# A change to a kernel

A Trainium2 kernel in raw Bass. Each change is traced through the code before it is run; then its result is given, and at the end why.

## The inputs

From the reference program:

~~~python
kernel_name = 'mk_seq_postln_d1_jaxref_r4_444ed0'
_drawn_inputs = setup_inputs
def setup_inputs(seed: int=0):
    np.random.seed(seed)
    _w = jnp.asarray
    def _L0_attn_setup():
        import jax, jax.numpy as jnp
        import numpy as np
        STAGES = 3
        CAUSAL = True
        def sine_positional_encoding(T, D, dtype=jnp.float32):
            pos = jnp.arange(T, dtype=dtype)[:, None]
            i = jnp.arange(D)[None, :]
            angle = pos / jnp.power(jnp.asarray(10000.0, dtype), (2 * (i // 2)).astype(dtype) / D)
            return jnp.where(i % 2 == 0, jnp.sin(angle), jnp.cos(angle))
        key = jax.random.key(seed)
        kX, kWp, kbp, kWf, kbf = jax.random.split(key, 5)
        B, T, D = (4, 1024, 256)
        X = jax.random.normal(kX, (B, T, D), dtype=jnp.float32)
        Wp = jax.random.normal(kWp, (D, (STAGES + 1) * D), dtype=jnp.float32) / np.sqrt(D)
        bp = jnp.zeros(((STAGES + 1) * D,), dtype=jnp.float32)
        Wf = jax.random.normal(kWf, (D, STAGES * D), dtype=jnp.float32) / np.sqrt(D)
        bf = jnp.zeros((STAGES * D,), dtype=jnp.float32)
        return {'X': X, 'Wp': Wp, 'bp': bp, 'Wf': Wf, 'bf': bf}
    _L0_attn_in = _L0_attn_setup()
    def _L0_ffn_setup():
        import jax, jax.numpy as jnp
        import numpy as np
        DIM = 256
        HIDDEN = 768
        SCALE = 1.0 / 127.0
        def _dequant(w_int, dtype):
            return w_int.astype(dtype) * jnp.asarray(SCALE, dtype)
        key = jax.random.key(seed)
        k_x, k_g, k_u, k_d = jax.random.split(key, 4)
        x = jax.random.normal(k_x, (4, 512, DIM), dtype=jnp.float32)
        w_gate = jax.random.randint(k_g, (HIDDEN, DIM), -127, 128, dtype=jnp.int32)
        w_up = jax.random.randint(k_u, (HIDDEN, DIM), -127, 128, dtype=jnp.int32)
        w_down = jax.random.randint(k_d, (DIM, HIDDEN), -127, 128, dtype=jnp.int32)
        return {'x': x, 'w_gate': w_gate, 'w_up': w_up, 'w_down': w_down}
    _L0_ffn_in = _L0_ffn_setup()
    _d = {'L0_attn_X': _L0_attn_in['X'], 'L0_attn_Wp': _L0_attn_in['Wp'], 'L0_attn_bp': _L0_attn_in['bp'], 'L0_attn_Wf': _L0_attn_in['Wf'], 'L0_attn_bf': _L0_attn_in['bf'], 'L0_ffn_w_gate': _L0_ffn_in['w_gate'], 'L0_ffn_w_up': _L0_ffn_in['w_up'], 'L0_ffn_w_down': _L0_ffn_in['w_down']}
    _x0 = _d['L0_attn_X']
    _d['L0_attn_X'] = jax.random.normal(jax.random.fold_in(jax.random.key(seed), 1), (4, 2048, 256), dtype=_x0.dtype)
    del _x0
    return _d
def setup_inputs(seed=0):
    import zlib
    import numpy as np
    out = dict(_drawn_inputs(seed))
    spreads = {'L0_attn_bp': (0.0, 0.1), 'L0_attn_bf': (0.0, 0.1)}
    factors = {}
    for name, (base, spread) in spreads.items():
        noise = np.random.default_rng([zlib.crc32(name.encode()), seed]).standard_normal(out[name].shape)
        drawn = base * np.exp(spread * noise) if base else spread * noise
        out[name] = jnp.asarray(drawn.astype(out[name].dtype))
    for name, factor in factors.items():
        out[name] = (out[name] * factor).astype(out[name].dtype)
    return out
~~~

## The kernel

This version passes the check below. Parts that the changes do not touch are left out, as marked.

~~~python
from contextlib import ExitStack
import numpy as np
import concourse.bass as bass
from concourse import mybir
F32 = mybir.dt.float32
F16 = mybir.dt.float16
I32 = mybir.dt.int32
F32R = mybir.dt.float32r
ALU = mybir.AluOpType
ACT = mybir.ActivationFunctionType
P = 128
NB, T, D = 4, 2048, 256
NS = 3
NA = T // P
NG, CG = 4, 64
W = NB * CG
KEEP = 47
NF = P // 2
NU = NS * NG
NE = NA - 1
NQ, CQ = 8, 8
QW = CQ * NB
NSUB, CS = 4, 16
TSLOT = 3
XTS = 3
XSS = 4
PBK = 4
KT = D // P
NL = 2 * P
HID = 768
HM = HID // P
NTOK = NB * P
NSEG = 8
EPS = 1e-5
XS = 2.0 ** 10
HS = 2.0 ** -2
QS = 1.0 / 127.0
def program(nc, XT, X, WP, BP, WF, BFC, BFR, POSR, CM, CB, EF, EI, ONES, IDENT, WGT, WUT, WDT, OUT):
    fscr_ap = nc.dram_tensor("filter_rows", [NS * D, NL * 2], F16).ap()
    gate_ap = nc.dram_tensor("gates", [NS, NA, P, NG * W], F32).ap()
    with ExitStack() as ctx:
        def sb(name, shape, dt=F32, scope=ctx):
            return scope.enter_context(nc.sbuf_tensor(name, shape, dt))
        def sem(name):
            return ctx.enter_context(nc.semaphore(name))
        def turned(i):
            return i % 2
        def taps(m):
            return slice(0, P) if turned(m // 2) else slice(P - 1, NL - 1)
        bank = [ctx.enter_context(nc.psum_tensor(f"bank{i}", [P, 512], F32)) for i in range(8)]
        y = sb("y", [P, NG, NA, W])
        ones = sb("ones", [P, P])
# ... lines 53 to 59 left out
        rs = sb("rs", [P, 2, NB])
# ... lines 61 to 70 left out
            zz = sb("zz", [P, NB, D], F32, ffn)
            oo = sb("oo", [P, 2, NB, D], F32, ffn)
        ef = sb("ef", [P, NA, 2, P], F16)
        ei = sb("ei", [P, 2, T])
        wfx = sb("wfx", [P, NU, 2, CG])
        bfr = sb("bfr", [P, NS * D])
        prod = sb("prod", [P, 3, 2, W])
        xt = sb("xt", [P, XTS, KT, NB, P])
        with ExitStack() as ffn:
            ident = sb("ident", [P, P], F32, ffn)
            wi = sb("wi", [P, 2, HID], I32, ffn)
            xr = sb("xr", [P, 2, NB, D], F32, ffn)
            wq = sb("wq", [P, 3, 2 * HID], F16, ffn)
            xh = sb("xh", [P, 2, KT, NTOK], F16, ffn)
            xl = sb("xl", [P, 2, KT, NTOK], F16, ffn)
            x1 = sb("x1", [P, 2, NB, D], F32, ffn)
            x1n = sb("x1n", [P, 3, NB, D], F32, ffn)
        xs = sb("xs", [P, XSS, 2, KT, P], F32R)
        bp = sb("bp", [P, (NS + 1) * D])
        posr = sb("posr", [P, 2, 2, P])
        bfc = sb("bfc", [P, NS * D // P])
        cb = sb("cb", [P, 4])
        cm = sb("cm", [P, 2, 2, P])
        wf = sb("wf", [P, 2, NS * D])
        spare = sb("spare", [P, 512])
        yh0 = sb("yh0", [P, NA, W], F16)
        yl0 = sb("yl0", [P, NA, W], F16)
# ... lines 98 to 100 left out
        with nc.sbuf_tensor("wps", [P, 2, KT, (NS + 1) * D], F32R) as wps:
# ... lines 102 to 105 left out
        wg = wq[:, 0].rearrange("p (k h) -> p k h", k=KT)
        wu = wq[:, 1].rearrange("p (k h) -> p k h", k=KT)
        wd = wq[:, 2].rearrange("p (k h) -> p k h", k=HM)
        wp = toep[:, 0].rearrange("p c l -> p (c l)").bitcast(F32).rearrange("p (k e) -> p k e", k=KT)
        st = toep[:, 1:3].rearrange("p u c l -> p (u c l)").bitcast(F32).rearrange("p (n s g w) -> p n s g w", n=2, s=2, g=NG)
        frow = yl0[:].rearrange("p a w -> p (a w)")[:, 0:NS * D // P * NL * 2].rearrange("p (m l h) -> p m l h", h=2, l=NL)
        ftmp = yh1[:].rearrange("p a w -> p (a w)").bitcast(F32)[:, 0:NS * D]
        b_state, b_out, b_y, b_norm = bank[1], bank[4:6], bank[6], bank[7]
        b_proj = bank[2:6]
        b_t, b_g, b_u, b_d = (bank[0], bank[6]), (bank[7], bank[2]), (bank[3], bank[1]), (bank[4], bank[5])
        s_wf = sem("s_wf")
        wp_in = sem("wp_in")
        bp_in = sem("bp_in")
        s_tab = sem("s_tab")
        s_ones = sem("s_ones")
        s_cm = sem("s_cm")
        c_done = sem("c_done")
        f_done = sem("f_done")
        f_zero = sem("f_zero")
# ... lines 125 to 146 left out
        yh_ready = sem("yh_ready")
        yl_ready = sem("yl_ready")
        toep_done = sem("toep_done")
        toep_out = sem("toep_out")
        st_done = sem("st_done")
        mult_done = sem("mult_done")
        r_done = sem("r_done")
        z_done = sem("z_done")
        gated = sem("gated")
        id_in = sem("id_in")
        w_in = [sem(f"w_in{k}") for k in range(2)]
        w_cast = sem("w_cast")
        xr_in = [sem(f"xr_in{k}") for k in range(2)]
        x1_ready = sem("x1_ready")
        stats = sem("stats")
        mean_ready = sem("mean_ready")
        var_ready = sem("var_ready")
        neg_ready = sem("neg_ready")
        root_ready = sem("root_ready")
        rstd = sem("rstd")
        const_ready = sem("const_ready")
        x1n_ready = sem("x1n_ready")
        tr_done = sem("tr_done")
        xh_ready = sem("xh_ready")
        xl_ready = sem("xl_ready")
        g_done = sem("g_done")
        u_done = sem("u_done")
        sg_ready = sem("sg_ready")
        hf_ready = sem("hf_ready")
        hh_ready = sem("hh_ready")
        hl_ready = sem("hl_ready")
        d_done = sem("d_done")
# ... lines 179 to 184 left out
        NT = NA * NB
        c_bank = (bank[6], bank[7], bank[1])
        def scale(u):
            return scl[:, u % 3:u % 3 + 1].bitcast(F32)
        def unscale(u):
            return iscl[:, u % 3:u % 3 + 1].bitcast(F32)
        def slot(s):
            return (s - NSUB) % TSLOT
        def b_toep(u, q):
            return bank[2] if u and q % 2 else bank[0]
        def loads(s):
            return 16 * ((s - NSUB - 1) // TSLOT + 1)
        def staged(m):
            return 16 * (m // 2 + 1)
        def add_x(eng, k):
            eng.tensor_tensor(x1[:, k % 2].rearrange("p b (g c) -> p b g c", g=NG),
                              y[:, :, k, :].rearrange("p g (c b) -> p b g c", b=NB),
                              xr[:, k % 2].rearrange("p b (g c) -> p b g c", g=NG), ALU.add).then_inc(x1_ready, 1)
        def count1(k):
            return 3 if k == 0 else k * 2 + 2
        def count2(k):
            return k * 2 + 3 if k + 2 < NA else NA + k
        with nc.Block() as block:
            @block.sync
            def _(sp):
                def load_x(m):
                    sp.dma_start(xt[:, m % XTS], XT[:, :, m % NA]).then_inc(xt_in[m % XTS], 16)
                def load_filter(s):
                    u, j = s // NSUB, s % NSUB
                    i, g = u // NG, u % NG
                    src = bass.AP(tensor=fscr_ap.tensor, offset=(i * D + g * CG + j * CS) * (2 * NL),
                                  ap=[[2, P], [2 * NL, CS], [1, 2 * P]])
                    sp.dma_start(toep[:, slot(s)], src).then_inc(toep_in[slot(s)], 16)
                def load_piece(q):
                    src = bass.AP(tensor=fscr_ap.tensor, offset=q * CQ * (2 * NL), ap=[[2, P], [2 * NL, CQ], [1, 2 * P]])
                    sp.dma_start(toep[:, 0, q % 2 * CQ:(q % 2 + 1) * CQ], src).then_inc(piece_in[q % 2], 16)
                def load_gate(u, q):
                    sp.dma_start(gate[:, 4 * q:4 * q + 4], gate_ap[u // NG, 4 * q:4 * q + 4, :, u % NG * W:(u % NG + 1) * W]
                                 .rearrange("a p w -> p a w")).then_inc(gate_in[q], 16)
                def load_rows(k):
                    sp.dma_start(xr[:, k % 2], xview[:, k]).then_inc(xr_in[k % 2], 16)
                def load_weights(e):
                    sp.dma_start(wi[:, e % 2].rearrange("p (k h) -> p k h", k=w_src[e].shape[1]), w_src[e]).then_inc(
                        w_in[e % 2], 16)
# ... lines 229 to 235 left out
                for m in range(2 * NA):
# ... lines 237 to 253 left out
                    if p == 1 and a in (12, 14):
                        sp.wait_ge(toep_done, NQ - 1 + (a - 12) // 2)
                        load_piece(NQ + (a - 12) // 2)
                    sp.wait_ge(proj_used, NB * (m + 1))
# ... lines 258 to 268 left out
                sp.wait_ge(g_out[1], NA // 2 * 48)
                load_filter(NSUB + 2)
                load_gate(0, 3)
                for u in range(NU):
                    if u == NU - 2:
                        load_rows(0)
                        load_weights(0)
                        load_weights(1)
                        load_rows(1)
                        sp.dma_start(ident[:], IDENT).then_inc(id_in, 16)
                    for j in range(4):
                        s = NSUB * (u + 1) + j
                        if s + TSLOT < NU * NSUB:
                            sp.wait_ge(toep_done, 2 * s + 2)
                            load_filter(s + TSLOT)
                        if u < NU - 1:
                            if u < NU - NG:
                                sp.wait_ge(sq_done, NG * NSEG + u * NSEG + 2 * j + 2)
                            else:
                                sp.wait_ge(gated, u * NA + 4 * j + 4)
                            load_gate(u + 1, j)
                def store(k):
                    sp.wait_ge(oo_ready, k * NB + NB + 1)
                    sp.dma_start(oview[:, k], oo[:, k % 2]).then_inc(out_done[k % 2], 16)
                for e in range(2, 6):
                    sp.wait_ge(w_cast, e - 1)
                    load_weights(e)
                for k in range(3):
                    sp.wait_ge(x1_ready, k + 1)
                    load_rows(k + 2)
                for k in range(NA):
                    if k + 5 < NA:
                        sp.wait_ge(x1_ready, k + 4)
                        load_rows(k + 5)
                    store(k)
                sp.wait_ge(out_done[0], NA // 2 * 16)
                sp.wait_ge(out_done[1], NA // 2 * 16)
            @block.tensor
            def _(pe):
                def project(n):
                    p = n // NT
                    pe.wait_ge(x_lo, n + 1)
                    if n >= PBK:
                        pe.wait_ge(proj_used, n - PBK + 1)
                    for k in range(KT):
                        if n == 0:
                            pe.wait_ge(wp_lo, k + 1)
                        for q, (hx, hw) in enumerate(((0, 0), (0, 1), (1, 0))):
                            mm = pe.matmul(b_proj[n % PBK][:, :], xs[:, n % XSS, hx, k, :],
                                           wps[:, hw, k, p * 512:(p + 1) * 512],
                                           start=(k == 0 and q == 0), stop=(k == KT - 1 and q == 2))
                    mm.then_inc(proj_done, 1)
                def state(u, k):
                    n = u * NE + k
                    e0 = k if turned(u // NG) else NA - 1 - k
                    if k == 0:
                        pe.wait_ge(yl_ready, NQ * (u + 1))
                    if n >= 1:
                        pe.wait_ge(mult_done, n)
                    for q, (e, v) in enumerate(((0, yh), (0, yl), (1, yh))):
                        mm = pe.matmul(b_state[:, 0:W], ef[:, e0, e, :], v[u % 2][:, k, :],
                                       start=(k == 0 and q == 0), stop=(k == NE - 1 and q == 2), skip_group_check=True)
                    mm.then_inc(st_done, 1)
                def toeplitz(u, q, part):
                    m = u * NQ + q
                    s = u * NSUB + q // 2
                    if part == 0:
# ... lines 336 to 342 left out
                        if m >= 1:
                            pe.wait_ge(toep_out, m if m <= NQ else m - 1)
                    for c in range(part * CQ // 2, (part + 1) * CQ // 2):
                        lag = toep[:, slot(s) if u else 0, q % 2 * CQ + c, :].rearrange("p (t h) -> p h t", h=2)
# ... lines 347 to 351 left out
                    if part == 1:
                        mm.then_inc(toep_done, 1)
                def norm(u):
                    pe.wait_ge(sq_done, NG * NSEG if u < NG else NG * NSEG + (u - NG + 1) * NSEG)
                    pe.matmul(b_norm[:, 0:NSEG], ones[:], nrm[:, u % NG, :],
                              start=True, stop=True).then_inc(norm_done, 1)
                def readout(u, a):
                    n = u * NE + a - 1
                    e0 = NA - 1 - a if turned(u // NG) else a
                    if n >= 2:
                        pe.wait_ge(z_done, n - 1)
                    pe.wait_ge(mult_done, n + 1)
                    for h in range(2):
                        mm = pe.matmul(b_out[n % 2][:, 0:W], ei[:, h, e0 * P:(e0 + 1) * P], prod[:, n % 3, h, :],
                                       start=(h == 0), stop=(h == 1))
                    mm.then_inc(r_done, 1)
                def transposes(k):
                    pe.wait_ge(x1n_ready, k * NB + NB)
                    if k >= 1:
                        pe.wait_ge(xl_ready, k * KT)
                    for t in range(KT):
                        for b in range(NB):
                            mm = pe.transpose(b_t[t][:, b * P:(b + 1) * P], x1n[:, k % 3, b, t * P:(t + 1) * P], ident[:])
                        mm.then_inc(tr_done, 1)
                def ffn_up(k, m, wt, dst):
                    pe.wait_ge(xh_ready, k * KT + KT)
                    pe.wait_ge(xl_ready, k * KT + KT)
                    for t in range(KT):
                        for v in (xh, xl):
                            mm = pe.matmul(dst[:, :], wt[:, t, m * P:(m + 1) * P], v[:, k % 2, t, :],
                                           start=(t == 0 and v is xh), stop=(t == KT - 1 and v is xl))
                    return mm
                def gate_part(k, m):
                    if m >= 2 or k >= 1:
                        pe.wait_ge(sg_ready, k * HM + m - 1)
                    ffn_up(k, m, wg, b_g[m % 2]).then_inc(g_done, 1)
                def up_part(k, m):
                    if m >= 2 or k >= 1:
                        pe.wait_ge(hf_ready, k * HM + m - 1)
                    ffn_up(k, m, wu, b_u[m % 2]).then_inc(u_done, 1)
                def down(k):
                    pe.wait_ge(hh_ready, k * HM + HM)
                    pe.wait_ge(hl_ready, k * HM + HM)
                    pe.wait_ge(zz_ready, k * 2 + 1)
                    for b in range(NB):
                        for m in range(HM):
                            for h in (hh, hl):
                                mm = pe.matmul(b_d[b // 2][:, (b % 2) * D:(b % 2 + 1) * D],
                                               h[:, k % 2, m, b * P:(b + 1) * P], wd[:, m, :],
                                               start=(m == 0 and h is hh), stop=(m == HM - 1 and h is hl))
                        if b % 2:
                            mm.then_inc(d_done, 1)
                for n in range(NT):
                    project(n)
# ... lines 406 to 435 left out
                for u in range(NU + 1):
                    for k in range(NA):
# ... lines 438 to 440 left out
                            toeplitz(u, NQ - 1, 1)
                        if u + 1 < NU:
                            if k % 2:
                                toeplitz(u + 1, k // 2, 0)
                            elif k:
                                toeplitz(u + 1, k // 2 - 1, 1)
                        if k == 1 and u + 2 < NU:
                            pe.wait_ge(norm_sum, u + 2)
                            norm(u + 2)
                        if k == 11 and u == NU - 1:
                            pe.wait_ge(id_in, 16)
                            pe.wait_ge(toep_out, NU * NQ)
                            transposes(0)
                        if k == 14 and u == NU - 1:
                            pe.wait_ge(w_cast, 6)
                            pe.wait_ge(norm_sum, NU)
                            gate_part(0, 0)
                        if k >= 2 and u < NU:
                            readout(u, k - 1)
                        if k == NA - 1 and u == NU - 1:
                            up_part(0, 0)
                            gate_part(0, 1)
                            pe.wait_ge(mult_done, NU * NE)
                            up_part(0, 1)
                        if k == 0 and u >= 1:
                            readout(u - 1, NA - 1)
                for k in range(NA):
                    for m in range(HM):
                        if m >= 2 or k >= 1:
                            gate_part(k, m)
                            up_part(k, m)
                        if m == 1:
                            if k + 1 < NA:
                                transposes(k + 1)
                            if k >= 1:
                                if k == 1:
                                    pe.wait_ge(z_done, NU * NE)
                                down(k - 1)
                down(NA - 1)
            @block.scalar
            def _(act):
                def split(n):
                    m, b = n // NB, n % NB
                    if b == 0:
                        act.wait_ge(xt_in[m % XTS], (m // XTS + 1) * 16)
                    if n >= XSS:
                        act.wait_ge(proj_done, n - XSS + 1)
                    src = xt[:, m % XTS][:, :, b, ::-1] if n < NT else xt[:, m % XTS][:, :, b, :]
                    nc.scalar.activation(xs[:, n % XSS, 0], src, ACT.Copy).then_inc(x_hi, 1)
                def weights(ks, cols):
                    nc.scalar.activation(wps[:, 0, ks, cols], wp[:, ks, cols], ACT.Copy).then_inc(wp_hi, 1)
                def first_squares(s):
                    act.wait_ge(proj_used, NB * (2 * s + 2))
                    for g in range(NG):
                        if NG * s + g:
                            act.wait_ge(sq_done, NG * s + g)
                        nc.scalar.activation(junk, y[:, g, 2 * s:2 * s + 2, :], ACT.Square,
                                             accum_out=nrm[:, g, s:s + 1]).then_inc(sq_done, 1)
                def high(u, q):
                    if q == 0:
                        act.wait_ge(scale_ready, u + 1)
                        if u >= 2:
                            act.wait_ge(st_done, (u - 1) * NE)
                    if u * NQ + q >= 1:
                        act.wait_ge(yl_ready, u * NQ + q)
                    cols = slice(q * QW, (q + 1) * QW)
                    nc.scalar.activation(b_y[:, :].rearrange("p (a w) -> p a w", w=QW), y[:, u % NG, :, cols], ACT.Copy,
                                         scale=scale(u)).then_inc(ys_ready, 1)
                    nc.scalar.activation(yh[u % 2][:, :, cols], y[:, u % NG, :, cols], ACT.Copy,
                                         scale=scale(u)).then_inc(yh_ready, 1)
                def evacuate(u, q):
                    m = u * NQ + q
                    act.wait_ge(toep_done, m + 1)
                    nc.scalar.activation(
                        y[:, u % NG, :, q * QW:(q + 1) * QW].rearrange("p a (c b) -> p c a b", b=NB),
                        b_toep(u, q)[:, :].rearrange("p (c a b) -> p c a b", c=CQ, b=NB), ACT.Copy,
                        scale=unscale(u)).then_inc(toep_out, 1)
                def square(u, s):
                    act.wait_ge(gated, u * NA + 2 * s + 2)
                    nc.scalar.activation(gate[:, 2 * s:2 * s + 2], y[:, u % NG, 2 * s:2 * s + 2], ACT.Square,
                                         accum_out=nrm[:, u % NG, s:s + 1]).then_inc(sq_done, 1)
                def cast(e):
                    act.wait_ge(w_in[e % 2], (e // 2 + 1) * 16)
                    nc.scalar.activation(wq[:, e // 2, e % 2 * HID:(e % 2 + 1) * HID], wi[:, e % 2], ACT.Copy).then_inc(
                        w_cast, 1)
                def split_x(k):
                    act.wait_ge(tr_done, k * KT + KT)
                    for t in range(KT):
                        nc.scalar.activation(xh[:, k % 2, t, :], b_t[t][:, :], ACT.Copy, scale=XS).then_inc(xh_ready, 1)
                def silu(k, m):
                    act.wait_ge(g_done, k * HM + m + 1)
                    if m >= 3 or k >= 1:
                        act.wait_ge(hf_ready, k * HM + m - 2)
                    nc.scalar.activation(sg[:, m % 3, :], b_g[m % 2][:, :], ACT.Silu, scale=QS / XS).then_inc(sg_ready, 1)
                def high_h(k, m):
                    act.wait_ge(hf_ready, k * HM + m + 1)
                    nc.scalar.activation(hh[:, k % 2, m, :], hf[:, m % 3, :], ACT.Copy).then_inc(hh_ready, 1)
                def normalise(dst, src, slot, b, done):
                    nc.scalar.activation(dst[:, b, :], src[:, b, :], ACT.Identity, bias=nb[:, slot, b:b + 1],
                                         scale=rs[:, slot, b:b + 1]).then_inc(done, 1)
                def norm1(k, parts):
                    act.wait_ge(rstd, k + 1 if k < 2 else count1(k - 2))
                    for b in parts:
                        normalise(x1n[:, k % 3], x1[:, k % 2], 0, b, x1n_ready)
                def norm2(k):
                    if k >= 2:
                        act.wait_ge(out_done[k % 2], k // 2 * 16)
                    act.wait_ge(rstd, count2(k + 1))
                    for b in range(NB):
                        normalise(oo[:, k % 2], zz, 1, b, oo_ready)
                act.dma_start(wp[:, :, 0:512], WP[:, :, 0:512]).then_inc(wp_in, 16)
                act.dma_start(bp[:], BP.partition_broadcast(P)).then_inc(bp_in, 16)
                for n in range(NT):
                    split(n)
# ... lines 555 to 606 left out
                        if u == NU - 1:
                            if 1 <= k <= 6:
                                cast(k - 1)
                            if k == 9:
                                norm1(0, range(NB))
                            if k == 11:
                                split_x(0)
                            if k == 13:
                                norm1(1, range(NB))
                for k in range(NA):
                    silu(k, 0)
                    silu(k, 1)
                    high_h(k, 0)
                    if k + 1 < NA:
                        split_x(k + 1)
                    high_h(k, 1)
                    silu(k, 2)
                    if k + 2 < NA and k >= 1:
                        act.wait_ge(zz_ready, k * 2 + 1)
                    for m in range(3, HM):
                        silu(k, m)
                        high_h(k, m - 1)
                        if m < HM - 1 and k + 2 < NA:
                            norm1(k + 2, range(2 * m - 6, 2 * m - 4))
                    high_h(k, HM - 1)
                    if k >= 1:
                        norm2(k - 1)
                norm2(NA - 1)
            @block.vector
            def _(dve):
                def weights(ks, cols, count):
                    dve.wait_ge(wp_hi, count)
                    nc.vector.tensor_tensor(wps[:, 1, ks, cols], wp[:, ks, cols], wps[:, 0, ks, cols].bitcast(F32),
                                            ALU.subtract).then_inc(wp_lo, 1)
                def collect(n):
                    p, m, b = n // NT, n // NB, n % NB
                    s, a = m % 2, m % NA
                    src = b_proj[n % PBK]
                    if b == 0 and m >= 2:
                        dve.wait_ge(g_out[s], staged(m - 2) if m - 2 < NA else NA // 2 * 16 + ((m - 2 - NA) // 2 + 1) * 32)
                    dve.wait_ge(proj_done, n + 1)
                    if p == 0:
# ... lines 649 to 652 left out
                        nc.vector.tensor_tensor(
                            st[:, s, 0].rearrange("p g (c b) -> p (g c) b", b=NB)[:, :, b],
                            src[:, D:2 * D], bp[:, D:2 * D], ALU.add).then_inc(proj_used, 1)
                    else:
                        nc.vector.tensor_tensor(
                            st[:, s].rearrange("p s g (c b) -> p (s g c) b", b=NB)[:, :, b],
                            src[:, :], bp[:, 2 * D:4 * D], ALU.add).then_inc(proj_used, 1)
                def factors(u):
                    dve.wait_ge(norm_done, u + 1)
# ... lines 662 to 672 left out
                def multiply(u, k):
                    n = u * NE + k
                    dve.wait_ge(st_done, n + 1)
                    if n >= 3:
                        dve.wait_ge(r_done, n - 2)
                    nc.vector.tensor_tensor(
                        prod[:, n % 3].rearrange("p r (c b) -> p r c b", b=NB),
                        b_state[:, 0:W].rearrange("p (c b) -> p c b", b=NB).unsqueeze(1).broadcast_to([P, 2, CG, NB]),
                        wfx[:, u].unsqueeze(3).broadcast_to([P, 2, CG, NB]), ALU.mult).then_inc(mult_done, 1)
                def coefficients(i):
                    dve.wait_ge(c_done, i + 1)
                    if i == 0:
                        dve.wait_ge(s_cm, 48)
                    for r in range(2):
                        sign = r == 1 and turned(i)
                        nc.vector.scalar_tensor_tensor(
                            out=wfx[:, i * NG:(i + 1) * NG, r, :],
                            in0=bfr[:, i * D:(i + 1) * D].rearrange("p (g c) -> p g c", c=CG),
                            scalar=cb[:, 2 * turned(i) + r:2 * turned(i) + r + 1],
                            in1=c_bank[i][:, r * D:(r + 1) * D].rearrange("p (g c) -> p g c", c=CG),
                            op0=ALU.mult, op1=ALU.subtract if sign else ALU.add).then_inc(wfx_ready, 1)
                def gather(u, a):
                    n = u * NE + a - 1
                    if a == 1:
                        dve.wait_ge(toep_out, NQ * (u + 1))
                    dve.wait_ge(r_done, n + 1)
                    nc.vector.scalar_tensor_tensor(
                        out=y[:, u % NG, a, :], in0=b_out[n % 2][:, 0:W], scalar=unscale(u),
                        in1=y[:, u % NG, a, :], op0=ALU.mult, op1=ALU.add).then_inc(z_done, 1)
                def low(u, q):
                    dve.wait_ge(yh_ready, u * NQ + q + 1)
                    cols = slice(q * QW, (q + 1) * QW)
                    dve.wait_ge(ys_ready, u * NQ + q + 1)
                    nc.vector.tensor_tensor(
                        yl[u % 2][:, :, cols], b_y[:, :].rearrange("p (a w) -> p a w", w=QW),
                        yh[u % 2][:, :, cols], ALU.subtract).then_inc(yl_ready, 1)
                def row_stats(src, slot, count):
                    for b in range(NB):
                        last = nc.vector.bn_stats(bst[:, slot, b, :], src[:, b, :])
                    last.then_inc(stats, 1)
                    dve.wait_ge(stats, count)
                    if count >= 2:
                        dve.wait_ge(rstd, count - 1 if count < 5 or count >= 2 * NA - 2 else count - 2)
                    nc.vector.memset(tick[:, 0:1], 0.0)
                    for b in range(NB):
                        last = nc.vector.bn_aggr(mv[:, slot, b, :], bst[:, slot, b, :])
                    last.then_inc(mean_ready, 1)
                def stats1(k, count):
                    dve.wait_ge(x1_ready, k + 1)
                    row_stats(x1[:, k % 2], 0, count)
                def low_x(k):
                    for t in range(KT):
                        dve.wait_ge(xh_ready, k * KT + t + 1)
                        nc.vector.scalar_tensor_tensor(out=xl[:, k % 2, t, :], in0=b_t[t][:, :], scalar=XS,
                                                       in1=xh[:, k % 2, t, :], op0=ALU.mult,
                                                       op1=ALU.subtract).then_inc(xl_ready, 1)
                def product(k, m):
                    dve.wait_ge(u_done, k * HM + m + 1)
                    dve.wait_ge(sg_ready, k * HM + m + 1)
                    if m >= 3 or k >= 1:
                        dve.wait_ge(hl_ready, k * HM + m - 2)
                    nc.vector.scalar_tensor_tensor(out=hf[:, m % 3, :], in0=b_u[m % 2][:, :], scalar=HS * QS / XS,
                                                   in1=sg[:, m % 3, :], op0=ALU.mult, op1=ALU.mult).then_inc(hf_ready, 1)
                def sum2(k):
                    dve.wait_ge(oo_ready, k * NB + 1)
                    for h in range(2):
                        dve.wait_ge(d_done, k * 2 + h + 1)
                        nc.vector.scalar_tensor_tensor(
                            out=zz[:, 2 * h:2 * h + 2, :], in0=b_d[h][:, :].rearrange("p (b c) -> p b c", b=2),
                            scalar=QS / HS, in1=x1n[:, k % 3, 2 * h:2 * h + 2, :], op0=ALU.mult,
                            op1=ALU.add).then_inc(zz_ready, 1)
                def stats2(k, count):
                    dve.wait_ge(zz_ready, k * 2 + 2 + 1)
                    row_stats(zz, 1, count)
                nc.vector.memset(minus[:], -1.0)
                nc.vector.memset(epst[:], EPS)
                nc.vector.memset(mhalf[:], -0.5).then_inc(const_ready, 1)
                dve.sem_inc(zz_ready, 1)
                dve.sem_inc(oo_ready, 1)
                for m in range(0, 6, 4):
                    nc.vector.memset(frow[:, m:m + 2, 0:P - 1, :], 0.0)
                    nc.vector.memset(frow[:, m:m + 2, NL - 1:NL, :], 0.0)
                nc.vector.memset(frow[:, 2:4, P:NL, :], 0.0).then_inc(f_zero, 1)
                weights(slice(0, 1), slice(0, 512), 1)
                weights(slice(1, 2), slice(0, 512), 2)
# ... lines 758 to 794 left out
                        if u < NU and k < NE:
                            multiply(u, k)
                        if k % 2 == 0 and u + 1 < NU:
                            low(u + 1, k // 2)
                        if u == NU - 1:
                            if k in (6, 9):
                                stats1((k - 6) // 3, (k - 6) // 3 + 1)
                            if k == 13:
                                low_x(0)
                for k in range(NA):
                    product(k, 0)
                    product(k, 1)
                    if k + 1 < NA:
                        low_x(k + 1)
                    if k + 2 < NA:
                        stats1(k + 2, count1(k))
                    if k >= 1:
                        sum2(k - 1)
                    product(k, 2)
                    product(k, 3)
                    if k >= 1:
                        stats2(k - 1, count2(k))
# ... lines 817 to 821 left out
            def _(pool):
                def apply(u, a):
                    if a == 0:
                        pool.wait_ge(toep_out, NQ * (u + 1))
                    else:
                        pool.wait_ge(z_done, u * NE + a)
                    if a % 4 == 0:
                        pool.wait_ge(gate_in[a // 4], (u + 1) * 16)
                    nc.gpsimd.tensor_tensor(y[:, u % NG, a, :], y[:, u % NG, a, :], gate[:, a, :],
                                            ALU.mult).then_inc(gated, 1)
                def add(k):
                    pool.wait_ge(xr_in[k % 2], (k // 2 + 1) * 16)
                    add_x(nc.gpsimd, k)
                def root(slot, count):
                    pool.wait_ge(mean_ready, count)
                    nc.gpsimd.tensor_tensor(rs[:, slot], mv[:, slot, :, 1], epst[:], ALU.add).then_inc(var_ready, 1)
                    nc.gpsimd.tensor_tensor(nb[:, slot], mv[:, slot, :, 0], minus[:], ALU.mult).then_inc(neg_ready, 1)
                    pool.wait_ge(var_ready, count)
                    nc.gpsimd.tensor_tensor(rs[:, slot], rs[:, slot], mhalf[:], ALU.pow).then_inc(root_ready, 1)
                    pool.wait_ge(root_ready, count)
                    pool.wait_ge(neg_ready, count)
                    nc.gpsimd.tensor_tensor(nb[:, slot], nb[:, slot], rs[:, slot], ALU.mult).then_inc(rstd, 1)
                def low_h(k, m):
                    pool.wait_ge(hh_ready, k * HM + m + 1)
                    nc.gpsimd.tensor_tensor(hl[:, k % 2, m, :], hf[:, m % 3, :], hh[:, k % 2, m, :],
                                            ALU.subtract).then_inc(hl_ready, 1)
                pool.wait_ge(const_ready, 1)
                for n in range(2 * NT):
                    m, b = n // NB, n % NB
                    src = xt[:, m % XTS][:, :, b, ::-1] if n < NT else xt[:, m % XTS][:, :, b, :]
                    pool.wait_ge(x_hi, n + 1)
                    nc.gpsimd.tensor_tensor(xs[:, n % XSS, 1], src, xs[:, n % XSS, 0].bitcast(F32),
                                            ALU.subtract).then_inc(x_lo, 1)
                first_applied = ([], [], [], [0], [1], [2], [3, 4], [5], [6], [7, 8]) + tuple([k - 1] for k in range(10, NA))
                for u in range(NU + 1):
                    for k in range(NA):
                        if k == 0 and u >= 1:
                            apply(u - 1, NA - 1)
                        for a in first_applied[k] if u == 0 else [k - 1]:
                            if u < NU and a >= 0:
                                apply(u, a)
                        if u == NU - 1 and k in (4, 7):
                            pool.wait_ge(gated, u * NA + (k - 4) // 3 + 1)
                            add((k - 4) // 3)
                        if u == NU - 1 and k in (8, 11):
                            root(0, (k - 8) // 3 + 1)
                pool.wait_ge(x1n_ready, NB)
                add(2)
                for k in range(NA):
                    low_h(k, 0)
                    low_h(k, 1)
                    if k + 2 < NA:
                        pool.wait_ge(x1n_ready, k * NB + 2 * NB)
                        root(0, count1(k))
                    if k + 3 < NA:
# ... lines 877 to 879 left out
                    if k >= 1:
                        pool.wait_ge(oo_ready, (k - 1) * NB + 1)
                        root(1, count2(k))
                    low_h(k, 4)
                    low_h(k, 5)
                pool.wait_ge(oo_ready, (NA - 1) * NB + 1)
                root(1, 2 * NA)
def tables():
# ... lines 888 to 912 left out
def kernel(L0_attn_X, L0_attn_Wp, L0_attn_bp, L0_attn_Wf, L0_attn_bf, L0_ffn_w_gate, L0_ffn_w_up, L0_ffn_w_down):
    import concourse.bacc as bacc
    from concourse.bass_utils import run_bass_kernel_spmd
    X = np.asarray(L0_attn_X)
# ... lines 917 to 920 left out
    arrays = {
        "XT": X.reshape(NB, NA, P, KT, P).transpose(4, 3, 1, 0, 2),
        "X": X,
        "WP": np.asarray(L0_attn_Wp)[:, cols].reshape(KT, P, (NS + 1) * D).transpose(1, 0, 2),
        "BP": np.asarray(L0_attn_bp)[cols],
        "WF": np.stack([wf[0::2], wf[1::2]], 1),
        "BFC": bf.reshape(NS * D // P, P).T,
        "BFR": bf,
        "POSR": posr, "CM": cm, "CB": cb, "EF": ef, "EI": ei,
        "ONES": np.ones((P, P), np.float32), "IDENT": np.eye(P, dtype=np.float32),
        "WGT": np.asarray(L0_ffn_w_gate).T.reshape(KT, P, HID).transpose(1, 0, 2),
        "WUT": np.asarray(L0_ffn_w_up).T.reshape(KT, P, HID).transpose(1, 0, 2),
        "WDT": np.asarray(L0_ffn_w_down).T.reshape(HM, P, D).transpose(1, 0, 2),
    }
    nc = bacc.Bacc("TRN2", target_bir_lowering=False, num_devices=1, dynamic_dma_scratch_size=1024)
    ins, args = {}, []
    for name, a in arrays.items():
        ins[f"in_{name}"] = np.ascontiguousarray(a)
        args.append(nc.dram_tensor(f"in_{name}", a.shape, mybir.dt.from_np(a.dtype), kind="ExternalInput").ap())
    args.append(nc.dram_tensor("out_x", [NB, T, D], F32, kind="ExternalOutput").ap())
# ... lines 941 to 944 left out
~~~

## The check

Each version is built for the chip and then run in the instruction-level simulator with its race detector on. The run must end, and the outputs must be finite and agree with the reference within bounds. A version can fail by a data race, a semaphore race, a deadlock, NaN or inf, wrong values, a read of memory that it has not written, or a refusal by the build. The simulator fills memory that was never written with NaN and refuses most reads of bytes that still belong to an earlier tile.

## Change 1, to the kernel above

~~~diff
--- before.py
+++ after.py
@@ -35,7 +35,7 @@
 XS = 2.0 ** 10
 HS = 2.0 ** -2
 QS = 1.0 / 127.0
-def program(nc, XT, X, WP, BP, WF, BFC, BFR, POSR, CM, CB, EF, EI, ONES, IDENT, WGT, WUT, WDT, OUT):
+def program(nc, XT, X, WP, BP, WF, BFC, BFR, POSR, CM, CB, EF, EI, ONES, WGT, WUT, WDT, OUT):
     fscr_ap = nc.dram_tensor("filter_rows", [NS * D, NL * 2], F16).ap()
     gate_ap = nc.dram_tensor("gates", [NS, NA, P, NG * W], F32).ap()
     with ExitStack() as ctx:
@@ -77,14 +77,15 @@
         prod = sb("prod", [P, 3, 2, W])
         xt = sb("xt", [P, XTS, KT, NB, P])
         with ExitStack() as ffn:
-            ident = sb("ident", [P, P], F32, ffn)
             wi = sb("wi", [P, 2, HID], I32, ffn)
             xr = sb("xr", [P, 2, NB, D], F32, ffn)
             wq = sb("wq", [P, 3, 2 * HID], F16, ffn)
-            xh = sb("xh", [P, 2, KT, NTOK], F16, ffn)
-            xl = sb("xl", [P, 2, KT, NTOK], F16, ffn)
+            xh = sb("xh", [P, 2, NB, KT, P], F16, ffn)
+            xl = sb("xl", [P, 2, NB, KT, P], F16, ffn)
             x1 = sb("x1", [P, 2, NB, D], F32, ffn)
             x1n = sb("x1n", [P, 3, NB, D], F32, ffn)
+            xhn = sb("xhn", [P, 2, NB, D], F16, ffn)
+            xln = sb("xln", [P, 2, NB, D], F16, ffn)
         xs = sb("xs", [P, XSS, 2, KT, P], F32R)
         bp = sb("bp", [P, (NS + 1) * D])
         posr = sb("posr", [P, 2, 2, P])
@@ -112,7 +113,7 @@
         ftmp = yh1[:].rearrange("p a w -> p (a w)").bitcast(F32)[:, 0:NS * D]
         b_state, b_out, b_y, b_norm = bank[1], bank[4:6], bank[6], bank[7]
         b_proj = bank[2:6]
-        b_t, b_g, b_u, b_d = (bank[0], bank[6]), (bank[7], bank[2]), (bank[3], bank[1]), (bank[4], bank[5])
+        b_g, b_u, b_d = (bank[7], bank[2]), (bank[3], bank[1]), (bank[4], bank[5])
         s_wf = sem("s_wf")
         wp_in = sem("wp_in")
         bp_in = sem("bp_in")
@@ -153,7 +154,6 @@
         r_done = sem("r_done")
         z_done = sem("z_done")
         gated = sem("gated")
-        id_in = sem("id_in")
         w_in = [sem(f"w_in{k}") for k in range(2)]
         w_cast = sem("w_cast")
         xr_in = [sem(f"xr_in{k}") for k in range(2)]
@@ -166,7 +166,8 @@
         rstd = sem("rstd")
         const_ready = sem("const_ready")
         x1n_ready = sem("x1n_ready")
-        tr_done = sem("tr_done")
+        xh_in = [sem(f"xh_in{k}") for k in range(2)]
+        xl_in = [sem(f"xl_in{k}") for k in range(2)]
         xh_ready = sem("xh_ready")
         xl_ready = sem("xl_ready")
         g_done = sem("g_done")
@@ -275,7 +276,6 @@
                         load_weights(0)
                         load_weights(1)
                         load_rows(1)
-                        sp.dma_start(ident[:], IDENT).then_inc(id_in, 16)
                     for j in range(4):
                         s = NSUB * (u + 1) + j
                         if s + TSLOT < NU * NSUB:
@@ -287,6 +287,11 @@
                             else:
                                 sp.wait_ge(gated, u * NA + 4 * j + 4)
                             load_gate(u + 1, j)
+                def turn(k):
+                    for src, dst, ready, done in ((xhn, xh, xh_ready, xh_in), (xln, xl, xl_ready, xl_in)):
+                        sp.wait_ge(ready, k + 1)
+                        sp.dma_start_transpose(dst[:, k % 2].rearrange("p b t n -> p (b t) n"),
+                                               src[:, k % 2].rearrange("p b c -> p (b c)")).then_inc(done[k % 2], 16)
                 def store(k):
                     sp.wait_ge(oo_ready, k * NB + NB + 1)
                     sp.dma_start(oview[:, k], oo[:, k % 2]).then_inc(out_done[k % 2], 16)
@@ -294,12 +299,20 @@
                     sp.wait_ge(w_cast, e - 1)
                     load_weights(e)
                 for k in range(3):
-                    sp.wait_ge(x1_ready, k + 1)
-                    load_rows(k + 2)
+                    if k < 2:
+                        sp.wait_ge(x1_ready, k + 1)
+                        load_rows(k + 2)
+                        turn(k)
+                    else:
+                        sp.wait_ge(x1_ready, k + 1)
+                        load_rows(k + 2)
                 for k in range(NA):
                     if k + 5 < NA:
                         sp.wait_ge(x1_ready, k + 4)
                         load_rows(k + 5)
+                    if k + 2 < NA:
+                        sp.wait_ge(u_done, (k + 1) * HM)
+                        turn(k + 2)
                     store(k)
                 sp.wait_ge(out_done[0], NA // 2 * 16)
                 sp.wait_ge(out_done[1], NA // 2 * 16)
@@ -365,20 +378,12 @@
                         mm = pe.matmul(b_out[n % 2][:, 0:W], ei[:, h, e0 * P:(e0 + 1) * P], prod[:, n % 3, h, :],
                                        start=(h == 0), stop=(h == 1))
                     mm.then_inc(r_done, 1)
-                def transposes(k):
-                    pe.wait_ge(x1n_ready, k * NB + NB)
-                    if k >= 1:
-                        pe.wait_ge(xl_ready, k * KT)
-                    for t in range(KT):
-                        for b in range(NB):
-                            mm = pe.transpose(b_t[t][:, b * P:(b + 1) * P], x1n[:, k % 3, b, t * P:(t + 1) * P], ident[:])
-                        mm.then_inc(tr_done, 1)
                 def ffn_up(k, m, wt, dst):
-                    pe.wait_ge(xh_ready, k * KT + KT)
-                    pe.wait_ge(xl_ready, k * KT + KT)
+                    pe.wait_ge(xh_in[k % 2], (k // 2 + 1) * 16)
+                    pe.wait_ge(xl_in[k % 2], (k // 2 + 1) * 16)
                     for t in range(KT):
                         for v in (xh, xl):
-                            mm = pe.matmul(dst[:, :], wt[:, t, m * P:(m + 1) * P], v[:, k % 2, t, :],
+                            mm = pe.matmul(dst[:, :], wt[:, t, m * P:(m + 1) * P], v[:, k % 2, :, t, :],
                                            start=(t == 0 and v is xh), stop=(t == KT - 1 and v is xl))
                     return mm
                 def gate_part(k, m):
@@ -447,13 +452,10 @@
                         if k == 1 and u + 2 < NU:
                             pe.wait_ge(norm_sum, u + 2)
                             norm(u + 2)
-                        if k == 11 and u == NU - 1:
-                            pe.wait_ge(id_in, 16)
-                            pe.wait_ge(toep_out, NU * NQ)
-                            transposes(0)
                         if k == 14 and u == NU - 1:
                             pe.wait_ge(w_cast, 6)
                             pe.wait_ge(norm_sum, NU)
+                            pe.wait_ge(toep_out, NU * NQ)
                             gate_part(0, 0)
                         if k >= 2 and u < NU:
                             readout(u, k - 1)
@@ -470,8 +472,6 @@
                             gate_part(k, m)
                             up_part(k, m)
                         if m == 1:
-                            if k + 1 < NA:
-                                transposes(k + 1)
                             if k >= 1:
                                 if k == 1:
                                     pe.wait_ge(z_done, NU * NE)
@@ -524,9 +524,10 @@
                     nc.scalar.activation(wq[:, e // 2, e % 2 * HID:(e % 2 + 1) * HID], wi[:, e % 2], ACT.Copy).then_inc(
                         w_cast, 1)
                 def split_x(k):
-                    act.wait_ge(tr_done, k * KT + KT)
-                    for t in range(KT):
-                        nc.scalar.activation(xh[:, k % 2, t, :], b_t[t][:, :], ACT.Copy, scale=XS).then_inc(xh_ready, 1)
+                    act.wait_ge(x1n_ready, k * NB + NB)
+                    if k >= 2:
+                        act.wait_ge(xh_in[k % 2], k // 2 * 16)
+                    nc.scalar.activation(xhn[:, k % 2], x1n[:, k % 3], ACT.Copy, scale=XS).then_inc(xh_ready, 1)
                 def silu(k, m):
                     act.wait_ge(g_done, k * HM + m + 1)
                     if m >= 3 or k >= 1:
@@ -613,12 +614,11 @@
                                 split_x(0)
                             if k == 13:
                                 norm1(1, range(NB))
+                                split_x(1)
                 for k in range(NA):
                     silu(k, 0)
                     silu(k, 1)
                     high_h(k, 0)
-                    if k + 1 < NA:
-                        split_x(k + 1)
                     high_h(k, 1)
                     silu(k, 2)
                     if k + 2 < NA and k >= 1:
@@ -629,6 +629,8 @@
                         if m < HM - 1 and k + 2 < NA:
                             norm1(k + 2, range(2 * m - 6, 2 * m - 4))
                     high_h(k, HM - 1)
+                    if k + 2 < NA:
+                        split_x(k + 2)
                     if k >= 1:
                         norm2(k - 1)
                 norm2(NA - 1)
@@ -721,11 +723,11 @@
                     dve.wait_ge(x1_ready, k + 1)
                     row_stats(x1[:, k % 2], 0, count)
                 def low_x(k):
-                    for t in range(KT):
-                        dve.wait_ge(xh_ready, k * KT + t + 1)
-                        nc.vector.scalar_tensor_tensor(out=xl[:, k % 2, t, :], in0=b_t[t][:, :], scalar=XS,
-                                                       in1=xh[:, k % 2, t, :], op0=ALU.mult,
-                                                       op1=ALU.subtract).then_inc(xl_ready, 1)
+                    dve.wait_ge(xh_ready, k + 1)
+                    if k >= 2:
+                        dve.wait_ge(xl_in[k % 2], k // 2 * 16)
+                    nc.vector.scalar_tensor_tensor(out=xln[:, k % 2], in0=x1n[:, k % 3], scalar=XS, in1=xhn[:, k % 2],
+                                                   op0=ALU.mult, op1=ALU.subtract).then_inc(xl_ready, 1)
                 def product(k, m):
                     dve.wait_ge(u_done, k * HM + m + 1)
                     dve.wait_ge(sg_ready, k * HM + m + 1)
@@ -801,10 +803,12 @@
                                 stats1((k - 6) // 3, (k - 6) // 3 + 1)
                             if k == 13:
                                 low_x(0)
+                            if k == NA - 1:
+                                low_x(1)
                 for k in range(NA):
                     product(k, 0)
                     product(k, 1)
-                    if k + 1 < NA:
+                    if 1 <= k < NA - 1:
                         low_x(k + 1)
                     if k + 2 < NA:
                         stats1(k + 2, count1(k))
@@ -864,6 +868,8 @@
                             pool.wait_ge(gated, u * NA + (k - 4) // 3 + 1)
                             add((k - 4) // 3)
                         if u == NU - 1 and k in (8, 11):
+                            if k >= 11:
+                                pool.wait_ge(x1n_ready, NB)
                             root(0, (k - 8) // 3 + 1)
                 pool.wait_ge(x1n_ready, NB)
                 add(2)
@@ -927,7 +933,7 @@
         "BFC": bf.reshape(NS * D // P, P).T,
         "BFR": bf,
         "POSR": posr, "CM": cm, "CB": cb, "EF": ef, "EI": ei,
-        "ONES": np.ones((P, P), np.float32), "IDENT": np.eye(P, dtype=np.float32),
+        "ONES": np.ones((P, P), np.float32),
         "WGT": np.asarray(L0_ffn_w_gate).T.reshape(KT, P, HID).transpose(1, 0, 2),
         "WUT": np.asarray(L0_ffn_w_up).T.reshape(KT, P, HID).transpose(1, 0, 2),
         "WDT": np.asarray(L0_ffn_w_down).T.reshape(HM, P, D).transpose(1, 0, 2),
~~~

### Trace

1. The hunks, in order.
   - `program` loses IDENT. `ident` is dropped, `xh`/`xl` become `[P, 2, NB, KT, P]`, and `xhn`/`xln` `[P, 2, NB, D]` F16 are added in the ffn overlay.
   - `b_t` (banks 0 and 6), `id_in` and `tr_done` go. `xh_in[2]` and `xl_in[2]` come.
   - SP: the ident load goes. `turn(k)` is added, called for k=0,1 in the row loop and as `turn(k + 2)` in the store loop.
   - PE: `transposes` goes. `ffn_up` waits on `xh_in`/`xl_in` and reads `v[:, k % 2, :, t, :]`. The `toep_out` wait moves from k=11 to k=14.
   - ACT: `split_x` reads `x1n` and writes `xhn`. It is called for 0, 1, then k+2 at the end of iteration k.
   - DVE: `low_x` writes `xln`. `low_x(1)` moves to k=15 of u=11.
   - Pool: `x1n_ready >= NB` is added before `root(0, 2)`.
   - The host array IDENT goes.

2. Arguments. The arrays lose IDENT between ONES and WGT, as the parameter list does, so positions agree on the printed lines (program and kernel are partly left out).

3. Overlay bytes, counted from the start of the second ffn scope: wi 0-6144, xr -14336, wq -23552, xh -27648, xl -31744, x1 -39936, x1n -52224, xhn -56320, xln -60416. The old end was 52736. Over the same bytes: xs -8192, bp -12288, posr -14336, then bfc, cb, cm (2048), wf (6144) and spare (2048) to about 24.6K, yh0 to about 32.8K, yl0 to about 41K. The next three lines are left out. What lies under 52224-60416?

4. `yh1`/`yl1` are read by `state(11, k)` up to k=14, and `gate` by `apply(11, a)`. The passing version already wrote x1n slot 0 (40448-44544) at k=9 and slot 1 (to 48640) at k=13 of u=11, so neither `yh1` nor `yl1` can begin at 41K. `toep` (3*16*256*2 = 24576 bytes) is what fits there, reaching about 65.6K, and 60416 is inside it. This is an inference about unseen lines, but it is consistent. The last toep reader is `toeplitz(11, 7, 1)`, at k=0 of u=11. `apply(11, 0)` waits `toep_out >= 96`, then add, stats, root and norm1 follow, then `split_x(0)`. The xhn and xln writes are therefore ordered after it.

5. The 512-byte shift. wi and xr now cover xs, bp and posr, all setup or projection data, and are loaded at u=10. wq now also covers bfc and cb, and is cast in u=11. xh/xl lie over spare and yh0. yh0 is last read by unit 10, which is finished before `gated` reaches 177, so before x1_ready 1 and before `turn(0)`. No live buffer is met.

6. Transpose geometry. The source row is token n of batch b, with column b*256 + t*128 + j. The destination `"p b t n -> p (b t) n"` gives block (b t), partition j, column n, which is the element `wt[:, t, ...]` contracts with. `v[:, k % 2, :, t, :]` is [128, 4, 128] = 512 columns in b, n order, the old NTOK order. The matmul writes 512 fp32, one bank. x1n is already the fp32 source of both halves: high = f16(1024x), low = 1024x - high. The values are unchanged.

7. Is the DMA legal? The Trainium skill's page on DMA asks of a transpose HWDGE issue, an SBUF destination, 2-byte dtype, partitions a multiple of 16 and 32-byte alignment. SP issues it, F16, 128 partitions. The slot offset 2048 and xh offset 23552 are multiples of 32; the base of the scope is not visible. That page also warns of corruption when two streams transpose at once. All transposes come from SP, so there is one stream.

8. Slot reuse of xh. `turn(2)` follows `u_done >= 6`, all of `up_part(0, *)`, with the gate parts earlier in PE order. `turn(15)` is at k=13 after `u_done >= 84`, the end of ffn 13. The slot is free both times.

9. Slot reuse of xhn. `split_x(2)` waits `xh_in[0] >= 16`, which covers the DMA read. Does it cover the DVE read by `low_x(0)`? ACT has already passed `silu(0, 0)`, whose `g_done` needed PE's `xl_in[0] >= 16`, hence `xl_ready >= 1`. `low_x(0)` is complete. xln is guarded by `xl_in[k % 2] >= k // 2 * 16`.

10. Semaphore phases. Each `xh_in` parity gets 16 per visit. The next increment on parity 0 comes from `turn(2)`, after `xh_ready >= 3` (ACT past its wait for 16) and `u_done >= 6` (PE past its waits). For `xl_in`, `xl_ready >= 3` puts DVE past its wait. No two in-flight DMAs share a semaphore.

11. x1n reuse. `norm1(3)` writes slot 0 at k=1 after `zz_ready >= 3`, so after `sum2(0)`, which is behind `low_x(0)` in DVE order. `split_x(0)` is ordered through `xh_ready`.

12. Waits removed with `transposes`. `transposes(0)` carried `x1n_ready >= 4` ahead of `readout(11, 10)`, and thereby kept Pool's `root(0, 2)` off rs/nb while `norm1(0)` read them. The new Pool wait supplies exactly that. The `toep_out` wait stays ahead of `gate_part(0, 1)` into bank 2. `transposes(k+1)` ordered root for later k, but Pool already waits `x1n_ready >= k * NB + 2 * NB`.

13. Another removed order: ACT's old `split_x(1)` put `high_h(0, 1)` after `readout(11, 15)`. Now only `hf_ready >= 2` stands before it, and `up_part(0, 1)` precedes that readout. Can hh m=1 (bytes 1024-2048 of hh) hit what the readout reads? With ef first, it reads ei at 15872-16384 and 24064-24576, and prod slot 2 at 37888-39936. The declarations of hh, hl, sg and hf are left out. Block sizes 12288 and 6144 put hh or hl at 0, 6144, 12288, 18432 or 24576, and none of those starts makes m=1 overlap. The exact order cannot be checked, so a small doubt remains.

14. `low_x(1)` at DVE k=15 waits `xh_ready >= 2`, from ACT k=13 after `rstd >= 2`, from Pool k=11. That needs x1n_ready 4 from ACT k=9, which needs only root 1. `stats1(2)` still follows it, so the mv/bst order is kept.

15. Deadlock, start. PE k=14 needs `turn(0)`, which needs `low_x(0)` at DVE k=13 and `split_x(0)` at ACT k=11. SP reaches it after w_cast 4 and x1_ready 1. `load_rows(2)` precedes `turn(0)` and `load_rows(3)` precedes `turn(1)`. `add(2)` and `add(3)` need those.

16. Deadlock, steady state. `turn(2)` needs `xl_ready >= 3`, from `low_x(2)` after `product(1, 1)`, which needs ffn 1 from `turn(1)`. `store(0)` needs oo_ready 5, from ACT's end of iteration 1, which needs d and ffn 1 only. `turn(3)` needs `low_x(3)` after `product(2, 1)`, which needs `turn(2)`, issued before `store(0)`. Last trip: `turn(15)` at k=13 needs `low_x(15)` in DVE k=14, and ffn 14 is fed by `turn(14)`. No cycle.

17. Weighing. No fault is found in values, slots, counts or order. The riskiest new access is the SP transpose into xh, which is reread by PE. `sp.wait_ge(u_done, (k + 1) * HM)` closes its overwrite and `pe.wait_ge(xh_in[k % 2], (k // 2 + 1) * 16)` closes its read. Residual doubt lies in the left-out placements and in whether the builder takes the blocked transpose shape. The forecast is a pass.

Verdict before the run: it passes the check (chance of passing: 77 in 100).

### Result

The version passed the check. It also gave the right result on a Trainium2 chip.

## Why change 1 passed

A near version failed with a data race:

~~~text
RaceCondition: Single-core race (core 0)
WRITE(rs) without proper synchronization with prior op READ(rs) which is Activation instruction #539, but this WRITE is only synchronized with Activation instructions through #532.
Prior Instruction I-8835 : ACT Activation wait:S[rstd]>=1 out=[dt.float32@x1n_set:[[3072, 128], [1, 256]]] in=[dt.float32@x1_set:[[2048, 128], [1, 256]], dt.float32@nb_set:[[8, 128], [1, 1]], dt.float32@rs_set:[[8, 128], [1, 1]], 0] func=ActivationFunctionType.Identity  update:S[x1n_ready]++1
[cut]
~~~

From that version to this one:

~~~diff
--- before.py
+++ after.py
@@ -869,4 +869,6 @@
                             add((k - 4) // 3)
                         if u == NU - 1 and k in (8, 11):
+                            if k >= 11:
+                                pool.wait_ge(x1n_ready, NB)
                             root(0, (k - 8) // 3 + 1)
                 pool.wait_ge(x1n_ready, NB)
~~~

The easiest place to break was the scratch pair `rs`/`nb`. `norm1(0)` on ACT reads slot 0 after `rstd >= 1`. Pool's `root(0, 2)` rewrites the same slot 0 at k=11 of u=11.

In the earlier kernel, protection was indirect. `transposes(0)` waited `x1n_ready >= 4` on PE ahead of `readout(11, 10)`. DVE's gather of that readout raised `z_done`, and Pool's `apply(11, 10)` waited on it before `root(0, 2)`. Removing `transposes` removed this chain. `mean_ready >= 2` does not replace it: `stats1(1)` needs `rstd >= 1`, not the end of `norm1(0)`.

The line that keeps it right is `pool.wait_ge(x1n_ready, NB)` under `if k >= 11`. The near version differs only by that wait. Its message names an Activation waiting `S[rstd]>=1`, reading `rs_set` and `nb_set` and writing `x1n_set`, which is a normalise of `norm1(0)`. The WRITE of `rs` was synchronized only through Activation #532, while the read was #539. The writer is not named. It is likely the first `tensor_tensor` into `rs[:, slot]` of `root(0, 2)`. The deciding rule, that a rewrite must be ordered after the other engine's read, comes from the code and the message.

Later roots of slot 0 keep `pool.wait_ge(x1n_ready, k * NB + 2 * NB)`. The chip result was right too.

The trace in hindsight. The forecast was right. Step 12 decided it: it listed the wait that left with `transposes(0)` and the Pool wait that replaces it.

Step 13 is false where it treats the order of `high_h(0, 1)` after `readout(11, 15)` as lost ("Now only `hf_ready >= 2` stands before it"); that wait still carries the order. Its remark that the order of the left-out declarations cannot be checked is true. The printed DVE loop with `product` holds no gather, yet PE needs `z_done >= 180` before `down(0)`. So `gather(11, 15)`, with `r_done >= 180`, precedes `product(0, 0)`, and `hf_ready` implies the readout is done.

Step 16, "which needs d and ffn 1 only", is false. `split_x(3)` precedes `norm2(0)` and waits `x1n_ready >= 16` and `xh_in[1] >= 16`, and `norm2(0)` waits `rstd >= 5`. No cycle follows.

Steps 3 to 5 and 13 rested on left-out declarations. The result settles the placement doubt and the blocked transpose shape.

To carry over. When a block is removed from one engine, follow its waits through that engine's later instructions to the other engines. Small scratch reused by a third engine, as `rs` and `nb` are here, may have been ordered only through that block.
